# Index score accumulation: GpSimd's share of the weighted head sum extended from one query tile to two

A Trainium2 kernel in raw Bass, reviewed for correctness before it was run.

## The reference

~~~python
import numpy as np
import jax
import jax.numpy as jnp
def _softmax(x, axis=-1):
    return jax.nn.softmax(x, axis=axis)
def _gelu(x):
    return jax.nn.gelu(x, approximate=True)
def _silu(x):
    return jax.nn.silu(x)
def _sigmoid(x):
    return jax.nn.sigmoid(x)
def _layernorm(x, axis=-1, eps=1e-05):
    m = jnp.mean(x, axis=axis, keepdims=True)
    v = jnp.var(x, axis=axis, keepdims=True)
    return (x - m) / jnp.sqrt(v + eps)
def _scatter_add(tgt, idx, src, axis=0):
    return tgt.at[idx].add(src)
def _segment_sum(src, seg, n):
    return jax.ops.segment_sum(src, seg, n)
kernel_name = 'mk_seq_preln_d2_jaxref_r8_9f075a'
def setup_inputs(seed: int=0):
    np.random.seed(seed)
    _w = jnp.asarray
    def _L0_attn_setup():
        import jax, jax.numpy as jnp
        import numpy as np
        H = 512
        D = H // 4
        key = jax.random.key(seed)
        k1, k2, k3, k4, k5 = jax.random.split(key, 5)
        x = jax.random.normal(k1, (4, 512, H), dtype=jnp.float32)
        s_in = 1.0 / np.sqrt(H)
        Wqkv = jax.random.normal(k2, (H, 3 * D), dtype=jnp.float32) * s_in
        bqkv = jax.random.normal(k3, (3 * D,), dtype=jnp.float32) * 0.01
        Wo = jax.random.normal(k4, (D, H), dtype=jnp.float32) * (1.0 / np.sqrt(D))
        bo = jax.random.normal(k5, (H,), dtype=jnp.float32) * 0.01
        return {'x': x, 'Wqkv': Wqkv, 'bqkv': bqkv, 'Wo': Wo, 'bo': bo}
    _L0_attn_in = _L0_attn_setup()
    def _L0_ffn_setup():
        import jax, jax.numpy as jnp
        import numpy as np
        HID, INTER = (512, 1792)
        B, S = (2, 256)
        def _binary_diff_weight(w, base):
            d = w - base
            coeff = jnp.mean(jnp.abs(d))
            return base + coeff * jnp.sign(d)
        key = jax.random.key(seed)
        ks = jax.random.split(key, 7)
        return {'hidden_states': jax.random.normal(ks[0], (B, S, HID), dtype=jnp.float32), 'w1': jax.random.normal(ks[1], (INTER, HID), dtype=jnp.float32) * 0.02, 'mean_w1': jax.random.normal(ks[2], (INTER, HID), dtype=jnp.float32) * 0.02, 'w2': jax.random.normal(ks[3], (HID, INTER), dtype=jnp.float32) * 0.02, 'mean_w2': jax.random.normal(ks[4], (HID, INTER), dtype=jnp.float32) * 0.02, 'w3': jax.random.normal(ks[5], (INTER, HID), dtype=jnp.float32) * 0.02, 'mean_w3': jax.random.normal(ks[6], (INTER, HID), dtype=jnp.float32) * 0.02}
    _L0_ffn_in = _L0_ffn_setup()
    def _L1_attn_setup():
        import jax, jax.numpy as jnp
        import numpy as np
        B, S, HID = (1, 256, 512)
        H, NOPE, ROPE, VD = (32, 128, 64, 128)
        QKD = NOPE + ROPE
        Q_RANK, KV_RANK = (192, 64)
        IDX_H, IDX_D, TOPK = (16, 128, 128)
        EPS, THETA = (1e-05, 10000.0)
        def rmsnorm(x, w):
            return x * jax.lax.rsqrt(jnp.mean(x * x, axis=-1, keepdims=True) + EPS) * w
        def rope_interleaved(x, pos):
            d = x.shape[-1]
            inv_freq = 1.0 / THETA ** (jnp.arange(0, d, 2, dtype=jnp.float32) / d)
            ang = pos[:, None] * inv_freq[None, :]
            cos, sin = (jnp.cos(ang), jnp.sin(ang))
            x2 = x.reshape(*x.shape[:-1], d // 2, 2)
            x0, x1 = (x2[..., 0], x2[..., 1])
            return jnp.stack([x0 * cos - x1 * sin, x1 * cos + x0 * sin], axis=-1).reshape(x.shape)
        key = jax.random.key(seed)
        ks = jax.random.split(key, 12)
        s = 0.02
        return {'hidden_states': jax.random.normal(ks[0], (B, S, HID), jnp.float32), 'q_a_w': jax.random.normal(ks[1], (HID, Q_RANK), jnp.float32) * s, 'q_a_norm_w': jnp.ones((Q_RANK,), jnp.float32), 'q_b_w': jax.random.normal(ks[2], (Q_RANK, H * QKD), jnp.float32) * s, 'kv_a_w': jax.random.normal(ks[3], (HID, KV_RANK + ROPE), jnp.float32) * s, 'kv_a_norm_w': jnp.ones((KV_RANK,), jnp.float32), 'kv_b_w': jax.random.normal(ks[4], (KV_RANK, H * (NOPE + VD)), jnp.float32) * s, 'o_w': jax.random.normal(ks[5], (H * VD, HID), jnp.float32) * s, 'idx_wq_w': jax.random.normal(ks[6], (HID, IDX_H * IDX_D), jnp.float32) * s, 'idx_wk_w': jax.random.normal(ks[7], (HID, IDX_D), jnp.float32) * s, 'idx_weights_w': jax.random.normal(ks[8], (HID, IDX_H), jnp.float32) * s}
    _L1_attn_in = _L1_attn_setup()
    def _L1_ffn_setup():
        import jax, jax.numpy as jnp
        import numpy as np
        B_, S, D_IN, D_OUT = (4, 256, 512, 512)
        N, RANK, ALPHA = (8, 16, 32)
        SCALE = ALPHA / RANK
        key = jax.random.key(seed)
        kx, ka, kb, kw, kbias = jax.random.split(key, 5)
        x = jax.random.normal(kx, (B_, S, D_IN), dtype=jnp.float32)
        lora_A = jax.random.normal(ka, (N, RANK, D_IN), dtype=jnp.float32) * (1.0 / np.sqrt(D_IN))
        lora_B = jax.random.normal(kb, (N, D_OUT, RANK), dtype=jnp.float32) * (1.0 / np.sqrt(RANK))
        W = jax.random.normal(kw, (D_OUT, D_IN), dtype=jnp.float32) * (1.0 / np.sqrt(D_IN))
        bias = jax.random.normal(kbias, (D_OUT,), dtype=jnp.float32) * 0.01
        lora_weights = jnp.full((N,), 1.0 / N, dtype=jnp.float32)
        return {'x': x, 'lora_A': lora_A, 'lora_B': lora_B, 'W': W, 'bias': bias, 'lora_weights': lora_weights}
    _L1_ffn_in = _L1_ffn_setup()
    _d = {'L0_attn_x': _L0_attn_in['x'], 'L0_attn_Wqkv': _L0_attn_in['Wqkv'], 'L0_attn_bqkv': _L0_attn_in['bqkv'], 'L0_attn_Wo': _L0_attn_in['Wo'], 'L0_attn_bo': _L0_attn_in['bo'], 'L0_ffn_w1': _L0_ffn_in['w1'], 'L0_ffn_mean_w1': _L0_ffn_in['mean_w1'], 'L0_ffn_w2': _L0_ffn_in['w2'], 'L0_ffn_mean_w2': _L0_ffn_in['mean_w2'], 'L0_ffn_w3': _L0_ffn_in['w3'], 'L0_ffn_mean_w3': _L0_ffn_in['mean_w3'], 'L1_attn_q_a_w': _L1_attn_in['q_a_w'], 'L1_attn_q_a_norm_w': _L1_attn_in['q_a_norm_w'], 'L1_attn_q_b_w': _L1_attn_in['q_b_w'], 'L1_attn_kv_a_w': _L1_attn_in['kv_a_w'], 'L1_attn_kv_a_norm_w': _L1_attn_in['kv_a_norm_w'], 'L1_attn_kv_b_w': _L1_attn_in['kv_b_w'], 'L1_attn_o_w': _L1_attn_in['o_w'], 'L1_attn_idx_wq_w': _L1_attn_in['idx_wq_w'], 'L1_attn_idx_wk_w': _L1_attn_in['idx_wk_w'], 'L1_attn_idx_weights_w': _L1_attn_in['idx_weights_w'], 'L1_ffn_lora_A': _L1_ffn_in['lora_A'], 'L1_ffn_lora_B': _L1_ffn_in['lora_B'], 'L1_ffn_W': _L1_ffn_in['W'], 'L1_ffn_bias': _L1_ffn_in['bias'], 'L1_ffn_lora_weights': _L1_ffn_in['lora_weights']}
    _x0 = _d['L0_attn_x']
    _d['L0_attn_x'] = jax.random.normal(jax.random.fold_in(jax.random.key(seed), 1), (1, 1024, 512), dtype=_x0.dtype)
    del _x0
    return _d
def reference(L0_attn_x, L0_attn_Wqkv, L0_attn_bqkv, L0_attn_Wo, L0_attn_bo, L0_ffn_w1, L0_ffn_mean_w1, L0_ffn_w2, L0_ffn_mean_w2, L0_ffn_w3, L0_ffn_mean_w3, L1_attn_q_a_w, L1_attn_q_a_norm_w, L1_attn_q_b_w, L1_attn_kv_a_w, L1_attn_kv_a_norm_w, L1_attn_kv_b_w, L1_attn_o_w, L1_attn_idx_wq_w, L1_attn_idx_wk_w, L1_attn_idx_weights_w, L1_ffn_lora_A, L1_ffn_lora_B, L1_ffn_W, L1_ffn_bias, L1_ffn_lora_weights):
    def _L0_attn_ref(x, Wqkv, bqkv, Wo, bo):
        import jax, jax.numpy as jnp
        import numpy as np
        H = 512
        D = H // 4
        B, S, C = x.shape
        d = C // 4
        qkv = jnp.einsum('bsc,cf->bsf', x, Wqkv) + bqkv
        qkv = qkv.reshape(B, S, 3, d)
        q, k, v = (qkv[:, :, 0], qkv[:, :, 1], qkv[:, :, 2])
        scale = 1.0 / jnp.sqrt(jnp.float32(d)).astype(x.dtype)
        attn = jnp.einsum('bqd,bkd->bqk', q, k) * scale
        attn = jax.nn.softmax(attn, axis=-1)
        out = jnp.einsum('bqk,bkd->bqd', attn, v)
        return jnp.einsum('bqd,dc->bqc', out, Wo) + bo
    def _L0_ffn_ref(hidden_states, w1, mean_w1, w2, mean_w2, w3, mean_w3):
        import jax, jax.numpy as jnp
        import numpy as np
        HID, INTER = (512, 1792)
        B, S = (2, 256)
        def _binary_diff_weight(w, base):
            d = w - base
            coeff = jnp.mean(jnp.abs(d))
            return base + coeff * jnp.sign(d)
        W1 = _binary_diff_weight(w1, mean_w1)
        W2 = _binary_diff_weight(w2, mean_w2)
        W3 = _binary_diff_weight(w3, mean_w3)
        gate = jnp.einsum('bsh,ih->bsi', hidden_states, W1)
        up = jnp.einsum('bsh,ih->bsi', hidden_states, W3)
        h = jax.nn.silu(gate) * up
        return jnp.einsum('bsi,hi->bsh', h, W2)
    def _L1_attn_ref(hidden_states, q_a_w, q_a_norm_w, q_b_w, kv_a_w, kv_a_norm_w, kv_b_w, o_w, idx_wq_w, idx_wk_w, idx_weights_w):
        import jax, jax.numpy as jnp
        import numpy as np
        B, S, HID = (1, 256, 512)
        H, NOPE, ROPE, VD = (32, 128, 64, 128)
        QKD = NOPE + ROPE
        Q_RANK, KV_RANK = (192, 64)
        IDX_H, IDX_D, TOPK = (16, 128, 128)
        EPS, THETA = (1e-05, 10000.0)
        def rmsnorm(x, w):
            return x * jax.lax.rsqrt(jnp.mean(x * x, axis=-1, keepdims=True) + EPS) * w
        def rope_interleaved(x, pos):
            d = x.shape[-1]
            inv_freq = 1.0 / THETA ** (jnp.arange(0, d, 2, dtype=jnp.float32) / d)
            ang = pos[:, None] * inv_freq[None, :]
            cos, sin = (jnp.cos(ang), jnp.sin(ang))
            x2 = x.reshape(*x.shape[:-1], d // 2, 2)
            x0, x1 = (x2[..., 0], x2[..., 1])
            return jnp.stack([x0 * cos - x1 * sin, x1 * cos + x0 * sin], axis=-1).reshape(x.shape)
        b, s, _ = hidden_states.shape
        pos = jnp.arange(s, dtype=jnp.float32)
        q_lat = rmsnorm(hidden_states @ q_a_w, q_a_norm_w)
        q = (q_lat @ q_b_w).reshape(b, s, H, QKD).transpose(0, 2, 1, 3)
        q_nope, q_pe = (q[..., :NOPE], q[..., NOPE:])
        ckv = hidden_states @ kv_a_w
        kv_lat, k_pe = (ckv[..., :KV_RANK], ckv[..., KV_RANK:])
        kv = (rmsnorm(kv_lat, kv_a_norm_w) @ kv_b_w).reshape(b, s, H, NOPE + VD).transpose(0, 2, 1, 3)
        k_nope, v = (kv[..., :NOPE], kv[..., NOPE:])
        q_pe = rope_interleaved(q_pe, pos)
        k_pe = rope_interleaved(k_pe[:, None, :, :], pos)
        scores = (jnp.einsum('bhqd,bhkd->bhqk', q_nope, k_nope) + jnp.einsum('bhqd,bhkd->bhqk', q_pe, k_pe)) * QKD ** (-0.5)
        iq = (hidden_states @ idx_wq_w).reshape(b, s, IDX_H, IDX_D)
        ik = hidden_states @ idx_wk_w
        iw = hidden_states @ idx_weights_w * IDX_H ** (-0.5)
        idx_scores = jnp.einsum('bqn,bnqk->bqk', iw, jax.nn.relu(jnp.einsum('bqnd,bkd->bnqk', iq, ik))) * IDX_D ** (-0.5)
        causal = pos[:, None] >= pos[None, :]
        idx_scores = jnp.where(causal, idx_scores, -jnp.inf)
        _, topk_idx = jax.lax.top_k(idx_scores, TOPK)
        bi = jnp.arange(b)[:, None, None]
        qi = jnp.arange(s)[None, :, None]
        topk_mask = jnp.zeros((b, s, s), bool).at[bi, qi, topk_idx].set(True)
        mask = topk_mask & causal
        scores = jnp.where(mask[:, None], scores, -jnp.inf)
        attn = jax.nn.softmax(scores, axis=-1)
        out = jnp.einsum('bhqk,bhkd->bqhd', attn, v).reshape(b, s, H * VD)
        return out @ o_w
    def _L1_ffn_ref(x, lora_A, lora_B, W, bias, lora_weights):
        import jax, jax.numpy as jnp
        import numpy as np
        B_, S, D_IN, D_OUT = (4, 256, 512, 512)
        N, RANK, ALPHA = (8, 16, 32)
        SCALE = ALPHA / RANK
        h = jnp.einsum('bsd,nrd->nbsr', x, lora_A)
        coef = (SCALE * lora_weights)[:, None, None]
        lora_out = jnp.einsum('nbsr,nor->bso', h, lora_B * coef)
        base = jnp.einsum('bsd,od->bso', x, W) + bias
        return base + lora_out
    x = L0_attn_x
    x = x + _L0_attn_ref(_layernorm(x, axis=-1), L0_attn_Wqkv, L0_attn_bqkv, L0_attn_Wo, L0_attn_bo)
    x = x + _L0_ffn_ref(_layernorm(x, axis=-1), L0_ffn_w1, L0_ffn_mean_w1, L0_ffn_w2, L0_ffn_mean_w2, L0_ffn_w3, L0_ffn_mean_w3)
    x = x + _L1_attn_ref(_layernorm(x, axis=-1), L1_attn_q_a_w, L1_attn_q_a_norm_w, L1_attn_q_b_w, L1_attn_kv_a_w, L1_attn_kv_a_norm_w, L1_attn_kv_b_w, L1_attn_o_w, L1_attn_idx_wq_w, L1_attn_idx_wk_w, L1_attn_idx_weights_w)
    x = x + _L1_ffn_ref(_layernorm(x, axis=-1), L1_ffn_lora_A, L1_ffn_lora_B, L1_ffn_W, L1_ffn_bias, L1_ffn_lora_weights)
    return x
_drawn_inputs = setup_inputs
def setup_inputs(seed=0):
    import zlib
    import numpy as np
    out = dict(_drawn_inputs(seed))
    spreads = {'L1_attn_q_a_norm_w': (1.0, 0.6),
     'L1_attn_kv_a_norm_w': (1.0, 0.6),
     'L1_ffn_lora_weights': (0.125, 0.2)}
    factors = {'L0_attn_bqkv': 4.53,
     'L0_attn_bo': 5.91,
     'L1_attn_q_a_w': 8.0,
     'L1_attn_q_b_w': 8.0,
     'L1_attn_idx_wq_w': 3.453,
     'L1_attn_idx_wk_w': 3.426,
     'L1_attn_idx_weights_w': 3.438,
     'L1_ffn_bias': 8.0}
    for name, (base, spread) in spreads.items():
        noise = np.random.default_rng([zlib.crc32(name.encode()), seed]).standard_normal(out[name].shape)
        drawn = base * np.exp(spread * noise) if base else spread * noise
        out[name] = jnp.asarray(drawn.astype(out[name].dtype))
    for name, factor in factors.items():
        out[name] = (out[name] * factor).astype(out[name].dtype)
    return out
~~~

## The kernel before

This version passed the check below.

Parts that the change does not touch are left out, as marked.

~~~python
from contextlib import ExitStack
import numpy as np
import concourse.bass as bass
from concourse import mybir
F32 = mybir.dt.float32
F32R = mybir.dt.float32r
BF16 = mybir.dt.bfloat16
I8 = mybir.dt.int8
ALU = mybir.AluOpType
ACT = mybir.ActivationFunctionType
AXX = mybir.AxisListType.X
P = 128
S = 1024
HID = 512
NT = S // P
NK = HID // P
D0 = 128
INTER = 1792
NI = INTER // P
HEADS, NOPE, ROPE, VD = 32, 128, 64, 128
QKD = NOPE + ROPE
QR, KR = 192, 64
IDXH, IDXD, TOPK = 16, 128, 128
PAIRS = HEADS // 2
LATW = QR + KR + ROPE + IDXH
LORA_N, LORA_R, LORA_SCALE = 8, 16, 2.0
EPS = 1e-5
BIG = 1.0e30
FUTURE = -3.0e38
TAKEN = -3.3e38
LIFT, SHRINK = 3.2e38, 1.0e-8
WCHUNKS = 2 * NI + 16
RING = []
for _c in range(WCHUNKS):
    _slot = _c % 4
    _users = [_n for _n in range(_c) if RING[_n][0] == _slot]
    RING.append((_slot, _users[-1] if _users else None, len(_users)))
DOWN_CHUNKS = {0: 2, 1: 3, 2: 3, 3: 3, 4: 3, 5: 2}
W2_FROM = NI // 2
TRI = [P * (t * (t + 1) // 2) for t in range(NT + 1)]
INDEX_TILES = ((1, 2, 3), (4, 5), (6, 7))
INDEX_COLS = ((P, 512), (512, 768), (768, 1024))
STEPS = 3 * IDXH
SPLIT_TILE, SPLIT_COLS = NT - 1, 512
PAIR_AT = {24: 0, 28: 1, 32: 2, 34: 3, 37: 4, 39: 5, 42: 6, 44: 7}
LATER = len(PAIR_AT)
TAIL_ORDER = [(_step[0], int(_step[1:])) for _step in
              "P8 F0 F1 P9 F2 F3 P10 P11 M0 P12 L0 M1 P13 L1 M2 P14 L2 P15 M3 L3".split()]
TAIL_ACT = {8: "F0 F1", 9: "F2 F3", 11: "E0 E1", 12: "R0 E2", 13: "R1 E3", 14: "R2"}
LAT_AT = 9
def ds(start, size):
    return bass.ds(start, size)
def items(order):
    return [(step[0], int(step[1:])) for step in order.split()]
ATT_PE = items("V1 S0 S1 V2 V3 S2 Z0 V4 V5 V6 V7 T0 S3 T1 S4 T2 S5 T3 S6 O0 T4 S7 Y0 Y1 T5 Y2 T6 Y3 T7 M0 O1 "
               "Y4 Y5 Y6 Y7")
ATT_ACT = items("G1 S0 G1 S1 G2 V0 G2 S2 G2 V1 T0 G1 T1 S3 C1 G1 T2 S4 C1 G1 T3 S5 C1 G1 S6 C1 G1 O0 T4 G1 S7 C1 T5 G2 "
                "T6 N0 T7 O1")
ATT_DVE = items("S0 S1 A2 V0 A2 S2 B0 A2 V1 A2 T0 S3 A1 T1 S4 A1 T2 S5 A1 T3 S6 A1 O0 A1 T4 S7 A1 Y0 Y1 T5 Y2 A2 T6 Y3 "
                "N0 T7 O1 Y4 Y5 Y6 Y7")
FIRST_CHUNKS = "CCCGGCC"
CHUNK_KIND = FIRST_CHUNKS + "".join(_kind * _n for _kind, _n in ATT_ACT if _kind in "CG")
CHUNK_KIND += "C" * (WCHUNKS - len(CHUNK_KIND))
SUM_APART = [_c for _c in range(WCHUNKS) if CHUNK_KIND[_c] == "G"]
ADD_AT = {16: (0,), 18: (1,), 20: (2,), 22: (3,), 28: (4, 5, 6, 7)}
PE_ORDER = """T9 Q0+ S11 T10 V0 S12 T11 Q1+ T12 S13 T13 V1 T14 S14 T15 S15 T16 T17 V2 S0+ T18 T19 S1+ Q2+ T20 T21 S2+ S3+
    T22 T23 Q3+ S4+ T0+ V3 T1+ T2+ S5+ S6+ T3+ S7+ Y0 Y1 T4+ T5+ Y2 S8+ S9+ T6+ T7+ Y3 S10+ T8+"""
DVE_ORDER = """C4 S10 T8 Q0+ T9 T10 S11 T11 V0 S12 T12 C5 S13 Q1+ C6 T13 V1 T14 S14 T15 S15 T16 T17 C7 S0+ T18 T19 S1+ V2
    T20 T21 S2+ C0+ S3+ T22 T23 Q2+ C1+ T0+ Q3+ S4+ V3 T1+ S5+ S6+ C2+ S7+ T2+ T3+ C3+ Y0 T4+ Y1 T5+ Y2 S8+ T6+
    T7+ S9+ Y3"""
ACT_ORDER = """T10 T11 V0 T12 R0+ S11 S12 S13 T13 V1 T14 T15 S14 T16 T17 S15 T18 V2 T19 R1+ T20 T21 S0+ S1+ T22 W0 T23 S2+
    S3+ T0+ V3 T1+ R2+ W1 S4+ S5+ T2+ S6+ T3+ S7+ T4+ R3+ T5+ T6+ S8+ T7+ S9+ T8+ S10+ T9+"""
POOL_ORDER = """S8 S9 G0+ S10 S11 S12 R0+ G1+ S13 S14 S15 R1+ S0+ S1+ W0 S2+ G2+ S3+ W1 G3+ S4+ S5+ R2+ S6+ R3+ S7+"""
LAST_PE = """T9 S11 T10 V0 S12 T11 T12 S13 T13 V1 T14 S14 T15 S15 T16 T17 V2 T18 T19 A0 T20 A1 T21 A3 T22 T23 A2
    B0 B1 B2 B3 V3"""
LAST_DVE = """C4 S10 T8 T9 T10 S11 T11 V0 S12 T12 C5 S13 C6 T13 V1 T14 S14 T15 S15 C7 T16 T17 P15 T18 V2 T19 T20 T21
    T22 T23"""
LAST_ACT = """T10 T11 V0 T12 S11 S12 S13 T13 V1 T14 T15 S14 T16 T17 S15 T18 V2 T19 T20 W0 T21 T22 T23"""
LAST_POOL = "S8 S9 S10 S11 S12 S13 S14 W0"
# ... lines 80 to 85 left out
Q_BANKS = (7, 7, 7, 3)
FINAL_BANKS = (1, 2, 3, 0)
Y_BANKS = (7, 6, 3, 6)
SUM_BANKS = (0, 1, 7, 2, 3, 4, 5, 6)
OUT_BANKS = (7, 2, 3, 4, 5, 6, 7, 2)
DOWN_FIRST = (7, 4, 5, 6, 0, 2, 1, 3)
NORM_ORDER = "T0 T1 T2 L0 T3 L1 L2 T4 T5 L3 T6 L4 T7 L5 L6 L7"
NORM_EVICT = "T0 T1 T2 L0 T3 L1 R T4 L2 T5 L3 T6 L4 T7 L5 L6 L7"
ROW_AT = {4: 192}
GROUPS = []
# ... lines 96 to 99 left out
NG = sum(map(len, GROUPS))
GROUP = [(_i, _c, min(4, _i % NT + 1 - 4 * _c)) for _i in range(16) for _c, _g in GROUPS[_i]]
def build(nc, x_in, wqkv, bqkv, wo, bo, w1, m1, w2, m2, w3, m3, qa, qan, qb, kva, kvan, kvb, ow,
# ... lines 103 to 105 left out
    with ctx:
        def sem(name):
            return ctx.enter_context(nc.semaphore(name))
        def sbin(scope, name, shape, dt=F32):
            return scope.enter_context(nc.sbuf_tensor(name, shape, dt))
# ... lines 111 to 130 left out
        ps = ctx.enter_context(nc.psum_tensor("ps", [P, 8, 512], F32))
# ... lines 132 to 179 left out
        i_scope = ExitStack()
        iw = sbin(i_scope, "iw", [P, NT, IDXH])
        ikT_h = sbin(i_scope, "ikT_h", [P, S], F32R)
        ikT_l = sbin(i_scope, "ikT_l", [P, S], F32R)
# ... lines 184 to 218 left out
        g_scope = ExitStack()
        gpart = sbin(g_scope, "gpart", [P, 2, SPLIT_COLS])
        g_scope.close()
        wf0 = sbin(r_scope, "wf0", [P, HID])
# ... lines 223 to 264 left out
        fd_whi, fd_w, fd_hhi, fd_h, fd_mm, ff_y, ff_x = sems("fd_", "whi w hhi h mm y x")
        lt_ld, lt_w, lt_mm, lt_ev, lt_norm, lt_tr, lt_hi, lt_lo = sems("lt_", "ld w mm ev norm tr hi lo")
        lt_rot, lt_v = sems("lt_", "rot v")
        ik_ld, ik_w, ik_mm, ik_hi, ik_lo = sems("ik_", "ld w mm hi lo")
        ix_wh, ix_w, ix_q, ix_qhi, ix_qlo, ix_s, ix_r, ix_acc, ix_mask = sems("ix_", "wh w q qhi qlo s r acc mask")
        ix_gr, ix_gm, ix_ga = sems("ix_", "gr gm ga")
        tk_max, tk_rep, tk_mask, tk_last = sems("tk_", "max rep mask last")
        pr_t, pr_tev, pr_mm, pr_out_w, pr_ev, pr_z, pr_sp = sems("pr_", "t tev mm out ev z sp")
# ... lines 273 to 311 left out
        def index_tiles(step):
            phase, head = divmod(step, IDXH)
            tiles = INDEX_TILES[phase]
            first = IDXH * sum(map(len, INDEX_TILES[:phase])) + head * len(tiles)
            return [(first + k, t) for k, t in enumerate(tiles)]
        def score_bank(n):
            return 2 + n % 4 if n < 48 else 2 + 2 * (n % 2)
        def score(n, t):
            return row_block(score_bank(n), t)
        def slot_free(n):
            return n - 3 if n < 48 else max(48, n - 1)
        def acc_of(t):
            return acc[:, TRI[t] - P:TRI[t + 1] - P]
        def wq_view(j, k, parts):
# ... lines 326 to 348 left out
        def _(sp):
# ... lines 350 to 379 left out
            sp.wait_ge(ff_up, 2 * NI)
            for a, w, src in ((0, QR, qa), (QR, KR + ROPE, kva), (QR + KR + ROPE, IDXH, iww)):
                sp.dma_start(wlat_raw[:, :, a:a + w], src.rearrange("(k p) n -> p k n", p=P)).then_inc(lt_ld, 16)
            sp.wait_ge(ff_y, NT)
            sp.dma_start(iwq_raw[:, 2], iwk.rearrange("(k p) n -> p k n", p=P)).then_inc(ik_ld, 16)
            def load_index(step):
# ... lines 386 to 389 left out
                sp.dma_start(iwq_raw[:, step % 3],
                             iwq.rearrange("(k p) n -> p k n", p=P)[:, :, ds(step % IDXH * IDXD, IDXD)])\
                    .then_inc(ix_slot[step % 3], 16)
            load_index(0)
# ... lines 394 to 400 left out
            def load_pair(j):
# ... lines 402 to 408 left out
                sp.dma_start(ow_raw[slot], ow[ds(j * 256, 256), :].rearrange("(a p) n -> p a n", p=P))\
                    .then_inc(pr_ldo[slot], 16)
            def load_final(part):
                if part < NK:
                    sp.dma_start(lB_sb[:, part, :].rearrange("p (n r) -> p n r", n=LORA_N),
                                 lB[:, tile(part), :].rearrange("n p r -> p n r")).then_inc(en_ld, 16)
                elif part < NK + LORA_N:
                    n = part - NK
                    sp.dma_start(lc_col[n * LORA_R:(n + 1) * LORA_R, :], row(lcoef[n:n + 1], 1, LORA_R)).then_inc(en_ld, 16)
                elif part == NK + LORA_N:
                    sp.dma_start(lA_sb[:], lA.rearrange("n r d -> (n r) d")).then_inc(en_ld, 16)
                elif part == NK + LORA_N + 1:
                    sp.dma_start(lW_sb[:], lW.rearrange("(k p) n -> p k n", p=P)).then_inc(en_ld, 16)
            def store_pair(j):
                sp.wait_ge(pr_sp, j + 1)
                part = f(pr_buf[j % 2])
                sp.dma_start(wq_d[:, 0:P, ds(j * 256, 256)].rearrange("m p n -> p m n"), part[:, :, 0:256])\
                    .then_inc(pr_st[j % 2], 16)
                sp.dma_start(wq_d[:, P:QR, ds(j * 256, 256)].rearrange("m p n -> p m n"),
                             part[0:QR - P, :, 256:512]).then_inc(pr_st[j % 2], 16)
                sp.dma_start(wuvo_d[:, ds(j * P, P), :].rearrange("m p n -> p m n"), part[:, :, 512:1024])\
                    .then_inc(pr_st[j % 2], 16)
            def load_wq(pair):
                cols, slot = ds(pair * 256, 256), pair % 2
                for m, dst in enumerate((wq_h, wq_l)):
                    sp.dma_start(f(dst[:, slot, 0, :]), wq_d[m, 0:P, cols]).then_inc(hd_ldq[slot], 16)
                    sp.dma_start(f(dst[0:KR, slot, 1, :]), wq_d[m, P:QR, cols]).then_inc(hd_ldq[slot], 16)
                sp.dma_start(f(wq_h[KR:P, slot, 1, :]), wq_d[0, P:QR, cols]).then_inc(hd_ldq[slot], 16)
            def load_wuvo(pair):
                for m, dst in enumerate((wuvo_h, wuvo_l)):
                    sp.dma_start(f(dst[:, pair % 2, :]), wuvo_d[m, ds(pair * P, P), :]).then_inc(hd_ldu[pair % 2], 16)
            for step in range(2, STEPS + 8):
                if step < STEPS:
                    load_index(step)
                if step == 22:
                    sp.wait_ge(lt_lo, NT)
                    load_pair(0)
                    load_pair(1)
                if step - 4 in PAIR_AT:
                    load_pair(PAIR_AT[step - 4] + 2)
                if step - 8 in PAIR_AT:
                    store_pair(PAIR_AT[step - 8])
                if step >= 24:
                    load_final(step - 24)
            for m in range(2):
                sp.wait_ge(pr_st[m], 48)
            sp.wait_ge(ix_acc, 7 * IDXH)
            sp.wait_ge(ix_ga, IDXH)
            load_wq(0)
            load_wq(1)
            for j in range(LATER, PAIRS):
                if j + 2 < PAIRS:
                    load_pair(j + 2)
                if j > LATER:
                    store_pair(j - 1)
                if j == LATER + 2:
                    sp.wait_ge(en_lo, NK)
                    for m, src in enumerate((wfin_h, wfin_l)):
                        sp.dma_start(wfin_d[m], f(src).rearrange("p k n -> p (k n)")).then_inc(en_st, 16)
            store_pair(PAIRS - 1)
            sp.wait_ge(tk_mask, 5)
            load_wuvo(0)
            for m in range(2):
                sp.wait_ge(pr_st[m], 48 * PAIRS // 2)
            sp.wait_ge(en_st, 32)
            sp.drain().then_inc(hd_go, 1)
            for pair in range(1, PAIRS):
                if pair + 1 < PAIRS:
                    sp.wait_ge(hd_q, 4 * pair)
                    load_wq(pair + 1)
                if pair >= 2:
                    sp.wait_ge(hd_y, 4 * pair)
                load_wuvo(pair)
# ... lines 482 to 490 left out
        def _(pool):
# ... lines 492 to 517 left out
                    bias_rows(ADD_AT[chunk])
                pool.wait_ge(ld_w[RING[chunk][0]], 32 * (RING[chunk][2] + 1))
                pool.tensor_tensor(slot, slot, base[m][:, s * width:(s + 1) * width], ALU.subtract).then_inc(wt_d, 1)
            pool.wait_ge(lt_ld, 48)
            pool.tensor_copy(wlat_h[:], wlat_raw[:])
            pool.drain()
            pool.tensor_tensor(wlat_l[:], wlat_raw[:], f(wlat_h[:]), ALU.subtract).then_inc(lt_w, 1)
            pool.wait_ge(ik_ld, 16)
            pool.tensor_copy(iwq_h[:, 1], iwq_raw[:, 2])
            pool.drain()
            pool.tensor_tensor(iwq_l[:, 1], iwq_raw[:, 2], f(iwq_h[:, 1]), ALU.subtract).then_inc(ik_w, 1)
            pool.memset(mbias[:, 0:P], 0.0)
            pool.drain()
            pool.affine_select(out=mbias[:, 0:P], in_=mbias[:, 0:P], compare_op=ALU.is_ge, fill=BIG, base=0,
                               pattern=[[-1, P]], channel_multiplier=1).then_inc(ix_mask, 1)
            def index_weights_lo(step):
                pool.wait_ge(ix_wh, step + 1)
                pool.tensor_tensor(iwq_l[:, step % 2], iwq_raw[:, step % 3], f(iwq_h[:, step % 2]),
                                   ALU.subtract).then_inc(ix_w, 1)
            def drop_later(phase):
                pool.wait_ge(ix_acc, (48, 80, 112)[phase])
                for t in INDEX_TILES[phase]:
                    d = acc[:, TRI[t] - P + t * P:TRI[t] + t * P]
                    pool.affine_select(out=d, in_=d, compare_op=ALU.is_ge, fill=FUTURE, base=0,
                                       pattern=[[-1, P]], channel_multiplier=1).then_inc(ix_mask, 1)
            def part_sum(head):
                part, total = gpart[:, head % 2, :], acc_of(SPLIT_TILE)[:, 0:SPLIT_COLS]
                w = iw[:, SPLIT_TILE, head:head + 1]
                pool.wait_ge(ix_gr, head + 1)
                if head == 0:
                    pool.tensor_scalar(total, part, w, 0.0, ALU.mult, ALU.add).then_inc(ix_ga, 1)
                else:
                    pool.tensor_scalar(part, part, w, 0.0, ALU.mult, ALU.add).then_inc(ix_gm, 1)
                    pool.wait_ge(ix_gm, head)
                    pool.wait_ge(ix_ga, head)
                    pool.tensor_tensor(total, total, part, ALU.add).then_inc(ix_ga, 1)
            def index_lo(step):
                lo, hi = INDEX_COLS[step // IDXH]
                pool.wait_ge(ix_qhi, step + 1)
                pool.tensor_tensor(iqT_l[:, step % 2, 0:hi - lo], iq_f[:, step % 2, 0:hi - lo],
                                   f(iqT_h[:, step % 2, 0:hi - lo]), ALU.subtract).then_inc(ix_qlo, 1)
            def lat_rotate(o):
                kp = lat[:, :, QR + KR:QR + KR + ROPE].rearrange("p t (i two) -> p t i two", two=2)
                kt = latn[:, :, 256:384].rearrange("p t (a b c) -> p t a b c", a=2, b=2)
                pool.tensor_tensor(rope_t[:, 0], kp[:, :, :, o], cosk[:], ALU.mult)
                pool.tensor_tensor(rope_t[:, 1], kp[:, :, :, 1 - o], sink[:], ALU.mult)
                pool.drain()
                pool.tensor_tensor(kt[:, :, o, 0, :], rope_t[:, 0], rope_t[:, 1], ALU.add if o else ALU.subtract)\
                    .then_inc(lt_rot, 1)
                pool.drain()
            def lat_values():
                lv = latn[:, :, 256:384].rearrange("p t (a b c) -> p t a b c", a=2, b=2)[:, :, :, 1, :]
                vt = v3[:].rearrange("p t (m a c) -> p t m a c", m=3, a=2)
                pool.wait_ge(lt_norm, 1)
                pool.tensor_copy(vt[:, :, 0], lv)
                pool.tensor_copy(vt[:, :, 2], lv)
                pool.drain()
                pool.tensor_tensor(vt[:, :, 1], lv, f(vt[:, :, 0]), ALU.subtract).then_inc(lt_v, 1)
            def topk_mask(phase):
                for k, t in enumerate(INDEX_TILES[phase]):
                    pool.wait_ge(tk_rep, (45, 78)[phase] + k + 1)
                    pool.tensor_scalar(mbias[:, TRI[t]:TRI[t + 1]], acc_of(t), TAKEN, BIG, ALU.is_gt, ALU.mult)\
                        .then_inc(tk_mask, 1)
            def split_pair(j):
# ... lines 582 to 584 left out
            for step in range(3):
                index_weights_lo(step)
            index_lo(0)
            for step in range(STEPS):
                if step + 1 < STEPS:
                    index_lo(step + 1)
                if step + 3 < STEPS:
                    index_weights_lo(step + 3)
                if step in (IDXH, 2 * IDXH):
                    drop_later(step // IDXH - 1)
                if step == 1:
                    pool.wait_ge(lt_ev, NT)
                    pool.wait_ge(ld_l, 16 * 6)
                    lat_rotate(0)
                elif step == 3:
                    lat_rotate(1)
                elif step == 10:
                    lat_values()
                elif step == 18:
                    pool.wait_ge(lt_lo, NT)
                    pool.memset(pr_out[:], 0.0).then_inc(pr_z, 1)
                elif step == 33:
                    topk_mask(0)
                if step - 2 in PAIR_AT:
                    split_pair(PAIR_AT[step - 2])
                if step > 2 * IDXH:
                    part_sum(step - 1 - 2 * IDXH)
            part_sum(IDXH - 1)
            drop_later(2)
            pool.wait_ge(ix_mask, NT)
            pool.memset(f(wq_l[KR:P, :, 1, :]), 0.0).then_inc(hd_wz, 1)
            pool.wait_ge(hd_wz, 1)
            topk_mask(1)
            def rotate_add(p, i):
                pool.wait_ge(hd_rc, 4 * p + i + 1)
                pool.tensor_tensor(rop[:, i % 2, 0, :], rop[:, i % 2, 0, :], rop[:, i % 2, 1, :], ALU.add)\
                    .then_inc(hd_rot, 1)
            def rotate_lo(p, i):
                h, n = divmod(i, 2)
                c = slice(512 * n, 512 * n + 512)
                pool.wait_ge(hd_qhi, 4 * p + i + 1)
                pool.tensor_tensor(qc_l[p % 2][:, h, c], rop[:, i % 2, 0, :], f(qc_h[p % 2][:, h, c]),
                                   ALU.subtract).then_inc(hd_qlo, 1)
            for kind, i in TAIL_ORDER:
                if kind == "P":
                    split_pair(i)
                elif kind == "F":
                    pool.wait_ge(en_hi, i + 1)
                    pool.tensor_tensor(wfin_l[:, i, :], wf[i % 2], f(wfin_h[:, i, :]), ALU.subtract).then_inc(en_lo, 1)
                elif kind == "M":
                    c = slice(512 * (i % 2), 512 * (i % 2) + 512)
                    pool.wait_ge(hd_ev, i + 1)
                    pool.tensor_tensor(rop[:, i % 2, 0, :], rop[:, i % 2, 0, :], cosq[:, c], ALU.mult).then_inc(hd_mc, 1)
# ... lines 638 to 681 left out
        def _(act):
            COPY = ACT.Copy
# ... lines 684 to 809 left out
            for step in NORM_EVICT.split():
                t = int(step[1:] or 0)
                if step[0] == "T":
                    act.wait_ge(ln_tr, NT * 2 + t + 1)
                    act.activation(xn_h[:, :, tile(t)], ps[:, t % 2, :].rearrange("p (k s) -> p k s", k=NK),
                                   COPY).then_inc(ln_hi, 1)
                elif step[0] == "L":
                    act.wait_ge(lt_mm, t + 1)
                    act.activation(lat[:, t, :], ps[:, 2 + t % 4, 0:LATW], COPY).then_inc(lt_ev, 1)
                elif step == "R":
                    sqrt(4, 4, 4)
            index_weights_hi(0)
            for b in range(2):
                act.wait_ge(ik_mm, b + 1)
                act.activation(ikT_h[:, b * 512:(b + 1) * 512], ps[:, b, :], COPY).then_inc(ik_hi, 1)
            def lat_hi(t):
                act.wait_ge(lt_tr, t + 1)
                act.activation(latT_h[:, :, tile(t)], ps[:, 6 + t % 2, 0:3 * P].rearrange("p (k s) -> p k s", k=3),
                               COPY).then_inc(lt_hi, 1)
            def index_hi(step):
                lo, hi = INDEX_COLS[step // IDXH]
                act.wait_ge(ix_q, step + 1)
                act.activation(iq_f[:, step % 2, 0:hi - lo], ps[:, step % 2, 0:hi - lo], COPY)
                act.activation(iqT_h[:, step % 2, 0:hi - lo], ps[:, step % 2, 0:hi - lo], COPY).then_inc(ix_qhi, 1)
            def index_relu(step):
                head = step % IDXH
                for n, t in index_tiles(step):
                    act.wait_ge(ix_s, n + 1)
                    if t == SPLIT_TILE:
                        reach(act, ix_ga, head - 1)
                        act.activation(gpart[:, head % 2, :], score(n, t)[:, 0:SPLIT_COLS], ACT.Relu).then_inc(ix_gr, 1)
                        part = score(n, t)[:, SPLIT_COLS:]
                        act.activation(part, part, ACT.Relu).then_inc(ix_r, 1)
                    else:
                        act.activation(score(n, t), score(n, t), ACT.Relu).then_inc(ix_r, 1)
            def pair_transposed(j):
                bank = pair_bank(j)
                act.wait_ge(pr_t, 2 * j + 1)
                reach(act, pr_mm, j)
                act.activation(kvbT[:].rearrange("p a n -> p (a n)"), ps[:, bank, 0:4 * KR], COPY).then_inc(pr_tev, 1)
                act.wait_ge(pr_t, 2 * j + 2)
                act.activation(qbT[:].rearrange("p a n -> p (a n)"), ps[:, bank + 1, 0:2 * QR], COPY).then_inc(pr_tev, 1)
                reach(act, pr_sp, j - 1)
                for k, parts in ((0, P), (1, QR - P)):
                    rot = qb_raw[0:parts, j % 2, k, :].rearrange("p (h r) -> p h r", h=2)[:, :, NOPE:QKD]\
                        .rearrange("p h (c two) -> p h two c", two=2)
                    last = act.activation(wq_view(j, k, parts)[:, :, :, 0, :], rot, COPY)
                last.then_inc(pr_pe, 1)
            def pair_evict(j):
                act.wait_ge(pr_mm, j + 1)
                for k, parts in ((0, P), (1, QR - P)):
                    src = ps[0:parts, pair_bank(j), 256 + P * k:256 + P * k + P]
                    act.activation(wq_view(j, k, parts)[:, :, :, 1, :],
                                   src.rearrange("p (h two c) -> p h two c", h=2, two=2), COPY,
                                   scale=-float(QKD) ** -0.5)
                act.activation(pr_out[:, j % 2, 512:1024], ps[:, pair_bank(j) + 1, :], COPY).then_inc(pr_out_w, 1)
# ... lines 866 to 877 left out
                if LAT_AT <= step < LAT_AT + NT:
                    lat_hi(step - LAT_AT)
                if step - 1 in PAIR_AT:
                    pair_evict(PAIR_AT[step - 1])
                if step in PAIR_AT:
                    if PAIR_AT[step] == 0:
                        act.wait_ge(pr_z, 1)
                    pair_transposed(PAIR_AT[step])
                index_relu(step)
                if step == 3:
                    sqrt(5, 16)
                if step - 1 in PAIR_AT:
                    pair_hi(PAIR_AT[step - 1])
            def rotate_hi(p, i):
                h, n = divmod(i, 2)
                act.wait_ge(hd_rot, 4 * p + i + 1)
                act.activation(qc_h[p % 2][:, h, 512 * n:512 * n + 512], rop[:, i % 2, 0, :],
                               COPY).then_inc(hd_qhi, 1)
            def rotate_evict(i):
                reach(act, hd_qlo, i - 1)
                act.wait_ge(hd_q, i + 1)
                act.activation(rop[:, i % 2, 0, :], ps[:, i, :], COPY)
                act.activation(rop[0:KR, i % 2, 1, :], ps[KR:P, i, :], COPY)
                act.activation(rop[KR:P, i % 2, 1, :], ps[0:KR, i, :], COPY).then_inc(hd_ev, 1)
            def final_evict(k):
                act.wait_ge(ix_ga, IDXH)
                act.wait_ge(en_mm, k + 1)
                reach(act, en_lo, k - 1)
                act.activation(wf[k % 2], ps[:, FINAL_BANKS[k], :], COPY).then_inc(en_f, 1)
                act.activation(wfin_h[:, k, :], ps[:, FINAL_BANKS[k], :], COPY).then_inc(en_hi, 1)
            act.wait_ge(en_ld, 16 * (2 + NK + LORA_N))
            act.activation(lc2_col[:], lc_col[:], COPY, scale=LORA_SCALE).then_inc(en_c, 1)
            pair_transposed(LATER)
            act.wait_ge(en_tb, 1)
            act.wait_ge(en_c, 1)
            act.activation(lBT[:], ps[:, 0, :], ACT.Identity, scale=lc2_col[:]).then_inc(en_bt, 1)
            for j in range(LATER, PAIRS):
                if j + 1 < PAIRS:
                    pair_transposed(j + 1)
                pair_evict(j)
                pair_hi(j)
                for step in TAIL_ACT.get(j, "").split():
                    i = int(step[1:])
                    if step[0] == "F":
                        final_evict(i)
                    elif step[0] == "E":
                        rotate_evict(i)
                    else:
                        if i == 0:
                            act.wait_ge(en_st, 32)
                        rotate_hi(0, i)
            for k, t in enumerate(INDEX_TILES[2]):
                act.wait_ge(tk_rep, 110 + k + 1)
                act.activation(mbias[:, TRI[t]:TRI[t + 1]], acc_of(t), ACT.Relu, bias=shift[:], scale=SHRINK)\
                    .then_inc(tk_last, 1)
            rotate_hi(0, 3)
            def sum_half(p, i):
                h, b = divmod(i, 2)
                mine, other = slice(KR * h, KR * h + KR), slice(KR * (1 - h), KR * (1 - h) + KR)
                act.wait_ge(hd_o, 4 * p + i + 1)
# ... lines 938 to 978 left out
        def _(dve):
# ... lines 980 to 1235 left out
            dve.wait_ge(lt_ev, NT)
            dve.tensor_scalar(iw[:], lat[:, :, QR + KR + ROPE:LATW], float(IDXH) ** -0.5 * float(IDXD) ** -0.5, None,
                              ALU.mult)
            dve.drain()
# ... lines 1240 to 1256 left out
            def lat_work(step):
# ... lines 1258 to 1262 left out
                    lat_squares(QR, KR)
                    lat_means(1, KR)
                    dve.drain().then_inc(rs_v, 1)
                elif step == 4:
                    newton(5, 16)
                    dve.wait_ge(ld_l, 16 * 6)
                elif step in (5, 6):
                    for t in range(4 * (step - 5), 4 * (step - 5) + 4):
                        lat_scale(t)
                elif step == 7:
                    dve.drain()
                    dve.tensor_copy(latn[:, :, QR:256], latn[:, :, P:QR]).then_inc(lt_norm, 1)
                elif LAT_AT <= step < LAT_AT + NT:
                    t = step - LAT_AT
                    src = ps[:, 6 + t % 2, :]
                    dve.wait_ge(lt_hi, t + 1)
                    dve.tensor_tensor(latT_l[:, :, tile(t)],
                                      src[:, 0:3 * P].rearrange("p (k s) -> p k s", k=3)[:, 0:3:2, :],
                                      f(latT_h[:, 0:3:2, tile(t)]), ALU.subtract)
                    dve.tensor_tensor(latT_h[KR:P, 1, tile(t)], src[KR:P, P:2 * P],
                                      f(latT_h[KR:P, 1, tile(t)]), ALU.subtract).then_inc(lt_lo, 1)
            def index_sum(step):
                head, tiles = step % IDXH, index_tiles(step)
                for n, t in tiles:
                    w = iw[:, t, head:head + 1]
                    c = slice(SPLIT_COLS if t == SPLIT_TILE else 0, (t + 1) * P)
                    dve.wait_ge(ix_r, n + 1)
                    if head == 0:
                        dve.tensor_scalar(acc_of(t)[:, c], score(n, t)[:, c], w, None, ALU.mult).then_inc(ix_acc, 1)
                    else:
                        dve.wait_ge(ix_acc, n - len(tiles) + 1)
                        dve.scalar_tensor_tensor(acc_of(t)[:, c], score(n, t)[:, c], w, acc_of(t)[:, c],
                                                 ALU.mult, ALU.add).then_inc(ix_acc, 1)
            def topk_round(step):
                tiles = index_tiles(step)
                for k, (n, t) in enumerate(tiles):
                    if step % IDXH == 0:
                        dve.wait_ge(ix_mask, t + 1)
                        if t == SPLIT_TILE:
                            dve.wait_ge(ix_ga, IDXH)
                        reach(dve, tk_rep, (0, 48, 80)[step // IDXH])
                    else:
                        dve.wait_ge(tk_rep, n - len(tiles) + 1)
                    dve.max(top8[:, k, :], acc_of(t)).then_inc(tk_max, 1)
                for k, (n, t) in enumerate(tiles):
                    dve.wait_ge(tk_max, n + 1)
                    dve.match_replace(acc_of(t), top8[:, k, :], acc_of(t), TAKEN).then_inc(tk_rep, 1)
            def rotate(p, i):
                c, bank = slice(512 * (i % 2), 512 * (i % 2) + 512), Q_BANKS[i]
                lo, hi = slice(0, KR), slice(KR, P)
                dve.wait_ge(hd_q, 4 * p + i + 1)
                reach(dve, hd_qlo, 4 * p + i - 1)
                dve.tensor_tensor(rop[:, i % 2, 0, :], ps[:, bank, :], cosq[:, c], ALU.mult)
                dve.tensor_tensor(rop[lo, i % 2, 1, :], ps[hi, bank, :], sinq[hi, c], ALU.mult)
                dve.tensor_tensor(rop[hi, i % 2, 1, :], ps[lo, bank, :], sinq[lo, c], ALU.mult).then_inc(hd_rc, 1)
            for step in range(STEPS):
                index_sum(step)
                lat_work(step)
                if step >= IDXH:
                    topk_round(step - IDXH)
            for step in range(2 * IDXH, STEPS):
                topk_round(step)
            dve.wait_ge(tk_mask, 5)
            dve.wait_ge(hd_go, 1)
            def output_add(i, bank):
                return dve.tensor_tensor(xt(i), xt(i), ps[:, bank, :], ALU.add).then_inc(hd_x, 1)
            def sum_add(p, i):
                h, b = divmod(i, 2)
                r = slice(KR * h, KR * h + KR)
                dve.wait_ge(hd_ocp, 4 * p + i + 1)
# ... lines 1333 to 1419 left out
        def _(pe):
# ... lines 1421 to 1596 left out
            def index_project(step):
                par, c = step % 2, slice(*INDEX_COLS[step // IDXH])
                pe.wait_ge(ix_w, step + 1)
                if step < 2:
# ... lines 1601 to 1607 left out
            def lat_transposes(t):
# ... lines 1609 to 1611 left out
                else:
                    reach(pe, lt_lo, t - 1)
                for k in range(3):
                    last = pe.transpose(ps[:, 6 + t % 2, tile(k)], latn[:, t, tile(k)], ident[:])
                last.then_inc(lt_tr, 1)
            def index_scores(step):
                par, first = step % 2, INDEX_COLS[step // IDXH][0]
                pe.wait_ge(ix_qlo, step + 1)
                for n, t in index_tiles(step):
# ... lines 1621 to 1627 left out
            def pair_transposes(j):
# ... lines 1629 to 1631 left out
                if j == LATER + 1:
                    pe.wait_ge(ix_acc, 7 * IDXH)
                for a in range(4):
                    last = pe.transpose(ps[:, bank, a * KR:(a + 1) * KR], kvb_raw[:, slot, tile(a)], ident[0:KR, 0:KR])
# ... lines 1636 to 1655 left out
            for step in range(STEPS):
# ... lines 1657 to 1660 left out
                if step in PAIR_AT:
                    if PAIR_AT[step] == 0:
                        pe.wait_ge(lt_lo, NT)
                    pair_transposes(PAIR_AT[step])
                index_scores(step)
                if step in PAIR_AT:
                    pair_products(PAIR_AT[step])
            def queries(p, i):
                h, n = divmod(i, 2)
                pe.wait_ge(hd_ldq[p % 2], 80 * (p // 2) + 80)
                if p == 0:
# ... lines 1672 to 1717 left out
            def head_period(period):
                for kind, i, p in steps(LAST_PE if period == PAIRS - 1 else PE_ORDER, period):
                    if kind == "S":
                        h, t = divmod(i, NT)
                        if t % 4 == 0:
                            pe.wait_ge(hd_qlo, 4 * p + i // 4 + 1)
# ... lines 1724 to 1749 left out
                    elif kind == "V":
                        h, b = divmod(i, 2)
                        end = GROUPS[4 * i + 3][-1][1]
                        ph, pl = (pTa_h, pTa_l) if b == 0 else (pTx_h, pTx_l)
# ... lines 1754 to 1829 left out
_INS = ['L0_attn_x', 'L0_attn_Wqkv', 'L0_attn_bqkv', 'L0_attn_Wo', 'L0_attn_bo', 'L0_ffn_w1', 'L0_ffn_mean_w1',
# ... lines 1831 to 1844 left out
def kernel(**inputs):
# ... lines 1846 to 1849 left out
    for name, a in [(n, inputs[n]) for n in _INS] + list(rope_tables().items()):
        a = np.ascontiguousarray(a)
        arrays[f"in_{name}"] = a
        args.append(nc.dram_tensor(f"in_{name}", a.shape, F32, kind="ExternalInput").ap())
    args.append(nc.dram_tensor("out", (1, S, HID), F32, kind="ExternalOutput").ap())
    for name, shape in (("wq", (2, QR, PAIRS * 256)), ("wuvo", (2, PAIRS * P, HID)),
                        ("wfin", (2, P, NK * HID))):
        args.append(nc.dram_tensor(name, shape, F32).ap())
# ... lines 1858 to 1860 left out
~~~

## The change

The index scores of a long query tile are summed over 16 heads. Tile 7 already sends its first 512 columns through ScalarE into `gpart`, and GpSimd weights and adds them, while VectorE takes the remaining columns. This version gives tile 5 the same split in the second phase, so VectorE has less to do during steps 16 to 31. One running `turn` from 0 to 31 drives the buffer parity and the semaphores `ix_gr`, `ix_gm` and `ix_ga` over both tiles, and a wait on the finished latent work guards the earlier first use of `gpart`.

~~~diff
--- before.py
+++ after.py
@@ -40,9 +40,9 @@
 TRI = [P * (t * (t + 1) // 2) for t in range(NT + 1)]
 INDEX_TILES = ((1, 2, 3), (4, 5), (6, 7))
 INDEX_COLS = ((P, 512), (512, 768), (768, 1024))
 STEPS = 3 * IDXH
-SPLIT_TILE, SPLIT_COLS = NT - 1, 512
+SPLIT_TILES, SPLIT_COLS = (5, 7), 512
 PAIR_AT = {24: 0, 28: 1, 32: 2, 34: 3, 37: 4, 39: 5, 42: 6, 44: 7}
 LATER = len(PAIR_AT)
 TAIL_ORDER = [(_step[0], int(_step[1:])) for _step in
               "P8 F0 F1 P9 F2 F3 P10 P11 M0 P12 L0 M1 P13 L1 M2 P14 L2 P15 M3 L3".split()]
@@ -452,9 +452,9 @@
                     load_final(step - 24)
             for m in range(2):
                 sp.wait_ge(pr_st[m], 48)
             sp.wait_ge(ix_acc, 7 * IDXH)
-            sp.wait_ge(ix_ga, IDXH)
+            sp.wait_ge(ix_ga, 2 * IDXH)
             load_wq(0)
             load_wq(1)
             for j in range(LATER, PAIRS):
                 if j + 2 < PAIRS:
@@ -539,18 +539,20 @@
                 for t in INDEX_TILES[phase]:
                     d = acc[:, TRI[t] - P + t * P:TRI[t] + t * P]
                     pool.affine_select(out=d, in_=d, compare_op=ALU.is_ge, fill=FUTURE, base=0,
                                        pattern=[[-1, P]], channel_multiplier=1).then_inc(ix_mask, 1)
-            def part_sum(head):
-                part, total = gpart[:, head % 2, :], acc_of(SPLIT_TILE)[:, 0:SPLIT_COLS]
-                w = iw[:, SPLIT_TILE, head:head + 1]
-                pool.wait_ge(ix_gr, head + 1)
+            def part_sum(turn):
+                group, head = divmod(turn, IDXH)
+                tile = SPLIT_TILES[group]
+                part, total = gpart[:, turn % 2, :], acc_of(tile)[:, 0:SPLIT_COLS]
+                w = iw[:, tile, head:head + 1]
+                pool.wait_ge(ix_gr, turn + 1)
                 if head == 0:
                     pool.tensor_scalar(total, part, w, 0.0, ALU.mult, ALU.add).then_inc(ix_ga, 1)
                 else:
                     pool.tensor_scalar(part, part, w, 0.0, ALU.mult, ALU.add).then_inc(ix_gm, 1)
-                    pool.wait_ge(ix_gm, head)
-                    pool.wait_ge(ix_ga, head)
+                    pool.wait_ge(ix_gm, turn - group)
+                    pool.wait_ge(ix_ga, turn)
                     pool.tensor_tensor(total, total, part, ALU.add).then_inc(ix_ga, 1)
             def index_lo(step):
                 lo, hi = INDEX_COLS[step // IDXH]
                 pool.wait_ge(ix_qhi, step + 1)
@@ -606,11 +608,11 @@
                 elif step == 33:
                     topk_mask(0)
                 if step - 2 in PAIR_AT:
                     split_pair(PAIR_AT[step - 2])
-                if step > 2 * IDXH:
-                    part_sum(step - 1 - 2 * IDXH)
-            part_sum(IDXH - 1)
+                if step > IDXH:
+                    part_sum(step - 1 - IDXH)
+            part_sum(2 * IDXH - 1)
             drop_later(2)
             pool.wait_ge(ix_mask, NT)
             pool.memset(f(wq_l[KR:P, :, 1, :]), 0.0).then_inc(hd_wz, 1)
             pool.wait_ge(hd_wz, 1)
@@ -831,14 +833,16 @@
                 act.wait_ge(ix_q, step + 1)
                 act.activation(iq_f[:, step % 2, 0:hi - lo], ps[:, step % 2, 0:hi - lo], COPY)
                 act.activation(iqT_h[:, step % 2, 0:hi - lo], ps[:, step % 2, 0:hi - lo], COPY).then_inc(ix_qhi, 1)
             def index_relu(step):
-                head = step % IDXH
+                turn = step - IDXH
                 for n, t in index_tiles(step):
                     act.wait_ge(ix_s, n + 1)
-                    if t == SPLIT_TILE:
-                        reach(act, ix_ga, head - 1)
-                        act.activation(gpart[:, head % 2, :], score(n, t)[:, 0:SPLIT_COLS], ACT.Relu).then_inc(ix_gr, 1)
+                    if t in SPLIT_TILES:
+                        if turn == 0:
+                            act.wait_ge(lt_lo, NT)
+                        reach(act, ix_ga, turn - 1)
+                        act.activation(gpart[:, turn % 2, :], score(n, t)[:, 0:SPLIT_COLS], ACT.Relu).then_inc(ix_gr, 1)
                         part = score(n, t)[:, SPLIT_COLS:]
                         act.activation(part, part, ACT.Relu).then_inc(ix_r, 1)
                     else:
                         act.activation(score(n, t), score(n, t), ACT.Relu).then_inc(ix_r, 1)
@@ -899,9 +903,9 @@
                 act.activation(rop[:, i % 2, 0, :], ps[:, i, :], COPY)
                 act.activation(rop[0:KR, i % 2, 1, :], ps[KR:P, i, :], COPY)
                 act.activation(rop[KR:P, i % 2, 1, :], ps[0:KR, i, :], COPY).then_inc(hd_ev, 1)
             def final_evict(k):
-                act.wait_ge(ix_ga, IDXH)
+                act.wait_ge(ix_ga, 2 * IDXH)
                 act.wait_ge(en_mm, k + 1)
                 reach(act, en_lo, k - 1)
                 act.activation(wf[k % 2], ps[:, FINAL_BANKS[k], :], COPY).then_inc(en_f, 1)
                 act.activation(wfin_h[:, k, :], ps[:, FINAL_BANKS[k], :], COPY).then_inc(en_hi, 1)
@@ -1284,9 +1288,9 @@
             def index_sum(step):
                 head, tiles = step % IDXH, index_tiles(step)
                 for n, t in tiles:
                     w = iw[:, t, head:head + 1]
-                    c = slice(SPLIT_COLS if t == SPLIT_TILE else 0, (t + 1) * P)
+                    c = slice(SPLIT_COLS if t in SPLIT_TILES else 0, (t + 1) * P)
                     dve.wait_ge(ix_r, n + 1)
                     if head == 0:
                         dve.tensor_scalar(acc_of(t)[:, c], score(n, t)[:, c], w, None, ALU.mult).then_inc(ix_acc, 1)
                     else:
@@ -1297,10 +1301,10 @@
                 tiles = index_tiles(step)
                 for k, (n, t) in enumerate(tiles):
                     if step % IDXH == 0:
                         dve.wait_ge(ix_mask, t + 1)
-                        if t == SPLIT_TILE:
-                            dve.wait_ge(ix_ga, IDXH)
+                        if t in SPLIT_TILES:
+                            dve.wait_ge(ix_ga, (SPLIT_TILES.index(t) + 1) * IDXH)
                         reach(dve, tk_rep, (0, 48, 80)[step // IDXH])
                     else:
                         dve.wait_ge(tk_rep, n - len(tiles) + 1)
                     dve.max(top8[:, k, :], acc_of(t)).then_inc(tk_max, 1)
~~~

## The check

The check is the build for the chip, then a run in the instruction-level simulator with its race detector on. The run must end, and the outputs must be finite and agree with the reference within bounds. The ways it can end:

A. it passes
B. a data race: two accesses to the same memory (SBUF, PSUM or DRAM) that nothing orders, a PSUM bank conflict among them
C. a semaphore race: a wait that different increments can meet, or an increment or clear that is not ordered with a wait and can change what the wait sees
D. deadlock or hang: instructions wait on each other for ever, whether the build finds the cycle, the simulator stops, or the run times out
E. NaN or inf turns up in an output or on the way
F. wrong values: finite, but they differ from the reference by more than the check allows
G. a read of memory that was never written or still holds another tile's data, or an access out of bounds
H. the build refuses the kernel: no space, an operand or instruction that the hardware rules do not allow, or a check of the builder such as low-precision accumulation
I. the chip stops the program with an error

## The review, before the run

**First use of `gpart` (least trust).** The buffer's scope is closed right after allocation, so its bytes are shared with other tensors. It is now first written at step 16 instead of step 32. ScalarE therefore gets a new wait in `index_relu`: `if turn == 0: act.wait_ge(lt_lo, NT)`.

`lt_lo` rises once per tile, on VectorE, in `lat_work`. The branch is `elif LAT_AT <= step < LAT_AT + NT`, with `LAT_AT = 9` and `NT = 8`. The increments therefore fall at steps 9 to 16, and the eighth belongs to `lat_work(16)`.

VectorE's loop runs `index_sum(step)` before `lat_work(step)`. Step 16 is phase 1, head 0, with `first = 48`, so `index_tiles(16)` is (48, tile 4) and (49, tile 5).
- ScalarE first does `lat_hi(7)`. It rectifies n=48, which brings `ix_r` to 49. At n=49, tile 5 is in `SPLIT_TILES` and `turn` is 0, so it waits for `lt_lo >= 8`.
- VectorE finished `lat_work(15)`, so `lt_lo` is 7. In `index_sum(16)` it consumes n=48, then waits on `dve.wait_ge(ix_r, n + 1)`, that is `ix_r >= 50`.
- The 50th `ix_r` increment is on the second `Relu` for n=49, behind ScalarE's wait. The eighth `lt_lo` increment is in `lat_work(16)`, behind VectorE's wait.

Each engine waits for the other. In the code shown, nothing else increments `lt_lo` or `ix_r`. The other waits on `lt_lo, NT` fit a total of eight: SP at step 22, GpSimd at step 18, PE at step 24. All of those come after step 16. The left-out head of `lat_work` could only help by moving tile 7 to an earlier step, and the visible branch contradicts that.

**Semaphore counts.** `ix_gr` and `ix_ga` each rise once per turn, to 32. `ix_gm` rises at every turn except 0 and 16. At turn 17 its 16th increment meets `turn - group = 16`, and at turn 31 the 30th meets 30. The final waits at `2 * IDXH` match. Safe.

**`gpart` reuse.** Slot `turn % 2` was last used by turn-2. `reach(act, ix_ga, turn - 1)` means turns 0 to turn-2 are complete. This also holds across the boundary between turns 15 and 16. Safe.

**GpSimd loop.** `part_sum(step - 1 - IDXH)` covers turns 0 to 30 at steps 17 to 47, and `part_sum(2 * IDXH - 1)` adds turn 31. Safe.

**Accumulator columns.** Tile 5 has 768 columns. GpSimd owns 0:512 and VectorE owns 512:768. `drop_later(1)` touches only 640:768, after `ix_acc` reaches 80, so it does not need GpSimd's share. Safe.

**Top-k of tile 5.** It waits for `ix_ga >= 16`. Turn 15 is summed in GpSimd's step 32 from data that ScalarE wrote in step 31. That wait forms no cycle visible here.

**PSUM.** Scores from n=48 use bank pairs 2–3 and 4–5. ScalarE reads the low half and rectifies the high half before `ix_r`, and VectorE's `ix_acc` follows. The order that frees a slot is unchanged.

**Aliases at steps 16 to 31.** Pair and final-weight loads already overlapped the old use of `gpart` at steps 32 to 47, so they should be disjoint from it. `wf` is guarded in `final_evict`. The layout itself is left out, so a small risk remains, but the run would stop before it mattered.

**Numerics.** Only the engine that does the multiply and add changes for those columns. Both forms are fp32, with a negligible difference.

A: 3%, B: 2%, C: 0.5%, D: 92%, E: 0.5%, F: 1%, G: 0.5%, H: 0.5%, I: 0%

Forecast: D

## The result

The version deadlocked.

~~~text
DeadlockException: Deadlock detected!
simulate(): machine quiescent with 37 timeline(s) still parked — deadlock:
  core 0 I-12124: parked on DeviceAcquire { device: Engine { engine: PE, component: WAIT_STAGE }, role: OTHER, parts: DeviceParts { mask: 65535, mode: 0 } }
  core 0 I-12124: parked on SemWait { wait: SyncWait { sync_type: semaphore, id: 190, ant_name: Some("ix_acc"), wait_mode: sem_ge_imm, wait_value: Some(50), wait_reg: None }, receive_overhead_ns: 29 }
  core 0 I-12125: parked on DeviceAcquire { device: Engine { engine: PE, component: WAIT_STAGE }, role: OTHER, parts: DeviceParts { mask: 65535, mode: 0 } }
  core 0 I-12126: parked on DeviceAcquire { device: Engine { engine: PE, component: WAIT_STAGE }, role: OTHER, parts: DeviceParts { mask: 65535, mode: 0 } }
  core 0 I-12127: parked on DeviceAcquire { device: Engine { engine: PE, component: WAIT_STAGE }, role: OTHER, parts: DeviceParts { mask: 65535, mode: 0 } }
  core 0 I-12128: parked on DeviceAcquire { device: Engine { engine: PE, component: WAIT_STAGE }, role: OTHER, parts: DeviceParts { mask: 65535, mode: 0 } }
  core 0 I-12129: parked on DeviceAcquire { device: Engine { engine: PE, component: WAIT_STAGE }, role: OTHER, parts: DeviceParts { mask: 65535, mode: 0 } }
  core 0 I-12131: parked on DeviceAcquire { device: Engine { engine: PE, component: WAIT_STAGE }, role: OTHER, parts: DeviceParts { mask: 65535, mode: 0 } }
  core 0 I-270: parked on SemWait { wait: SyncWait { sync_type: semaphore, id: 175, ant_name: Some("lt_lo"), wait_mode: sem_ge_imm, wait_value: Some(8), wait_reg: None }, receive_overhead_ns: 0 }
  core 0 I-2938: parked on SemWait { wait: SyncWait { sync_type: semaphore, id: 175, ant_name: Some("lt_lo"), wait_mode: sem_ge_imm, wait_value: Some(8), wait_reg: None }, receive_overhead_ns: 8 }
  core 0 I-2939: parked on DeviceAcquire { device: Engine { engine: Activation, component: WAIT_STAGE }, role: OTHER, parts: DeviceParts { mask: 65535, mode: 0 } }
  core 0 I-2941: parked on DeviceAcquire { device: Engine { engine: Activation, component: WAIT_STAGE }, role: OTHER, parts: DeviceParts { mask: 65535, mode: 0 } }
  core 0 I-2942: parked on DeviceAcquire { device: Engine { engine: Activation, component: WAIT_STAGE }, role: OTHER, parts: DeviceParts { mask: 65535, mode: 0 } }
  core 0 I-2944: parked on DeviceAcquire { device: Engine { engine: Activation, component: WAIT_STAGE }, role: OTHER, parts: DeviceParts { mask: 65535, mode: 0 } }
[cut]
~~~

## The repair

A later version passed the same check. Against the failing version:

~~~diff
--- before.py
+++ after.py
@@ -832,20 +832,18 @@
                 lo, hi = INDEX_COLS[step // IDXH]
                 act.wait_ge(ix_q, step + 1)
                 act.activation(iq_f[:, step % 2, 0:hi - lo], ps[:, step % 2, 0:hi - lo], COPY)
                 act.activation(iqT_h[:, step % 2, 0:hi - lo], ps[:, step % 2, 0:hi - lo], COPY).then_inc(ix_qhi, 1)
             def index_relu(step):
                 turn = step - IDXH
                 for n, t in index_tiles(step):
                     act.wait_ge(ix_s, n + 1)
                     if t in SPLIT_TILES:
-                        if turn == 0:
-                            act.wait_ge(lt_lo, NT)
                         reach(act, ix_ga, turn - 1)
                         act.activation(gpart[:, turn % 2, :], score(n, t)[:, 0:SPLIT_COLS], ACT.Relu).then_inc(ix_gr, 1)
                         part = score(n, t)[:, SPLIT_COLS:]
                         act.activation(part, part, ACT.Relu).then_inc(ix_r, 1)
                     else:
                         act.activation(score(n, t), score(n, t), ACT.Relu).then_inc(ix_r, 1)
             def pair_transposed(j):
                 bank = pair_bank(j)
                 act.wait_ge(pr_t, 2 * j + 1)
~~~

## Why

**The fault.** `index_relu` gained two lines: `if turn == 0:` and `act.wait_ge(lt_lo, NT)`. With `turn = step - IDXH`, turn 0 is step 16. The full count of `lt_lo`, which is 8, is reached inside VectorE's own step 16, in `lat_work(16)`, which comes after `index_sum(16)`.

`lt_lo` rises once per latent tile, in VectorE's branch `elif LAT_AT <= step < LAT_AT + NT:`. With `LAT_AT = 9` and `NT = 8` that is steps 9 to 16, so the eighth increment comes from `lat_work(16)`.

Phase 0 uses n = 0 to 47. Step 16 holds n=48 (tile 4) and n=49 (tile 5, now split).

- **ScalarE, in code order at step 16:** `lat_hi(7)`; the `Relu` of n=48, which takes `ix_r` to 49; for n=49 the wait for `lt_lo >= 8`; the `Relu` into `gpart`; the second `Relu`, which would take `ix_r` to 50.
- **VectorE, in code order at step 16:** `index_sum(16)`, which handles n=48 and then meets `dve.wait_ge(ix_r, n + 1)`, that is 50; then `lat_work(16)`, which would take `lt_lo` from 7 to 8.

ScalarE's wait stands before the 50th `ix_r` increment, and VectorE's wait stands before the eighth `lt_lo` increment. Neither engine can move.

**The message.** `I-2938` is parked on `lt_lo` with value 8, and the instructions numbered just after it are parked on the Activation engine's wait stage. That fits ScalarE's new wait. PE is parked on `ix_acc` at 50. The 50th `ix_acc` increment is VectorE's for n=49, behind its `ix_r` wait. The value matches `slot_free(51) = 50`, though the PE line that uses it is left out. PE is therefore a victim, not part of the two-engine cycle.

VectorE's own parked line is not among those printed, because the message is cut. Its place in the cycle comes from the code.

**The repair.** It deletes exactly those two lines and nothing else. ScalarE then performs both `Relu`s of n=49, `ix_r` reaches 50, VectorE finishes `index_sum(16)` and runs `lat_work(16)`, and `lt_lo` reaches 8. The rest of the change stayed as it was, including the `turn` numbering, the `2 * IDXH` waits and the GpSimd loop. The version passed, so none of those was a cause of failure.

This cures the deadlock: the edge that closed the cycle is gone. Whether the wait had protected anything must be judged separately. The race detector passed the version without it, so that run found no unordered access to the bytes under `gpart`. One ordering does remain before the first `gpart` write. On ScalarE `lat_hi(7)` comes before `index_relu(16)` and has `act.wait_ge(lt_tr, t + 1)`, so all eight latent transposes are done by then.

**Not settled.** The lines that allocate `gpart` and, after its scope is closed, `wf0` are printed, but most of the allocations around them are left out, so the full set of tensors that share its bytes is unknown, as is the ordering that makes step 16 a safe time to write them. The engine of `I-270`, also parked on `lt_lo` at 8, is not shown either. SP, GpSimd and PE have such waits later in their code.

## On a chip

A chip would hang too: the two waits are ordinary semaphore waits on two engines, and neither increment can ever be reached. The Trainium skill's "Debugging Trainium Hangs" names an unsatisfiable set of semaphore waits as a cause of kernel hangs, and the order of the waits comes from the code; no chip run is shown.

## The review in hindsight

The review was right in both letter and cause. The deciding step was to number the increments and then set each engine's step 16 in code order: "The 50th `ix_r` increment is on the second `Relu` for n=49, behind ScalarE's wait. The eighth `lt_lo` increment is in `lat_work(16)`, behind VectorE's wait." It rested on noticing that VectorE's loop calls `index_sum(step)` before `lat_work(step)`.

The review left one question open on which the repaired run bears. It described the wait as a guard for the earlier first use of `gpart`, but never asked whether that guard was needed. `lat_hi(7)`, already ahead of the write on ScalarE, orders it after all the latent transposes, and the repaired run passed with the wait gone.

Its remark that the pair and final-weight loads "should be disjoint" from `gpart` was an inference, marked as a small risk. The passing repair is consistent with it but does not show the layout.

The items it closed as safe, namely the counts of `ix_gr`, `ix_gm` and `ix_ga`, `gpart` reuse, the GpSimd loop and the accumulator columns, all stayed unchanged in the version that passed.

## What to carry to other kernels

When a change moves a buffer's first use earlier and adds a wait to protect it, find the exact trip that makes the last increment the wait needs. Then list what the incrementing engine must wait for ahead of that increment, in its own code order; if one of those waits depends on something behind the new wait, the two engines stop for good. A wait for a full count in the same step in which the last increment is made deserves this check first. Look also at which orderings already stand ahead of the access, since the added wait may not be needed at all.
